# A change to a kernel

A Trainium2 kernel in raw Bass. Each change is traced through the code before it is run; then its result is given, and at the end why.

## The inputs

From the reference program:

~~~python
kernel_name = 'mk_xattn_ffn_d2_seqx_r4_9d0046'
~~~

The reference program's inputs, by name, type and shape:

~~~text
x: float32 [2, 512, 1024]
ctx_4096: float32 [2, 1024, 1024]
L0_xattn_wq: float32 [1024, 1024]
L0_xattn_wk: float32 [256, 1024]
L0_xattn_wv: float32 [256, 1024]
L0_xattn_wo: float32 [1024, 1024]
L0_xattn_ln_w: float32 [1024]
L0_ffn_W_base: float32 [1024, 1024]
L0_ffn_b_base: float32 [1024]
L0_ffn_W_router: float32 [8, 1024]
L0_ffn_A: float32 [8, 16, 1024]
L0_ffn_B: float32 [8, 1024, 16]
L1_xattn_Wq: float32 [1024, 4096]
L1_xattn_Wk: float32 [1024, 512]
L1_xattn_Wv: float32 [1024, 512]
L1_xattn_Wo: float32 [4096, 1024]
L1_ffn_A_w: float32 [512, 1024]
L1_ffn_B_w: float32 [1024, 512]
L1_ffn_Wq_w: float32 [16, 1024]
L1_ffn_keys: float32 [64, 16]
~~~

## The kernel

This version passes the check below. Parts that the changes do not touch are left out, as marked.

~~~python
from contextlib import ExitStack
import concourse.bass as bass
from concourse import mybir
F32 = mybir.dt.float32
F32R = mybir.dt.float32r
ALU = mybir.AluOpType
ACT = mybir.ActivationFunctionType
X = mybir.AxisListType.X
ds = bass.ds
P = 128
B, T, D = 2, 512, 1024
S = 1024
DC = D // P
TT = T // P
H0, KV0, HD0 = 32, 8, 32
R0 = H0 // KV0
H1, KV1, HD1 = 32, 4, 128
R1 = H1 // KV1
S1 = S + T
# ... lines 20 to 26 left out
SCALE0 = 1.0 / float(HD0) ** 0.5
# ... lines 28 to 41 left out
UT = C0 // 2
GT = R0 * UT
NT0 = KV0 * GT
NK0 = 3 * HD0
# ... lines 46 to 48 left out
NACC = 96
X_WO0, X_B0, X_WO1, X_BW = 0, 8, 9, 41
NA = 45
NDONE = 7 * 11
NEV = 40
SLOT_S, SLOT_C, SLOT_E, SLOT_V, SLOT_A, SLOT_F, NSLOT = 0, 2, 4, 6, 8, 12, 16
STAGE = ([SLOT_C, SLOT_C + 1, SLOT_E, SLOT_E + 1]
         + [SLOT_S, SLOT_S + 1, SLOT_E, SLOT_E + 1, SLOT_V, SLOT_V + 1, SLOT_C, SLOT_C + 1] * 2
         + [SLOT_A + i for i in range(4)] + [SLOT_F + i for i in range(4)])
NST = len(STAGE)
ST_K0, ST_K1, ST_V1, ST_KV1 = 0, 4, 12, 20
PT1 = 3
NPT = 3
# ... lines 62 to 68 stand in the diff
NDV = 33
def block_program(nc, x_in, ctxT, w_kv0, w_kv1, wq0, wo0, lnw, wbase, bbase, a0, b0, wr0,
                  wq1, wo1, aw, bw, wr1, keysT, out):
    ctx = ExitStack()
    with ctx:
        def sb(name, shape, dt, stack=ctx):
            return stack.enter_context(nc.sbuf_tensor(name, shape, dt))
        def sem(name):
# ... lines 77 to 83 stand in the diff
        act = sb("act", [P, DC, T], F32)
        xn = act[:, :, :].rearrange("p (t a) n -> p t (a n)", t=TT)
# ... lines 86 to 91 stand in the diff
        ah = sb("ah", [P, 2, T], F32R)
        al = sb("al", [P, 2, T], F32R)
        sgh, sgl = ah, al
        ident = sb("ident", [P, P], F32)
        lnw_sb = sb("lnw_sb", [P, DC], F32)
        wr0_raw = sb("wr0_raw", [P, DC, E0], F32)
        wr1_raw = sb("wr1_raw", [P, DC, RD1], F32)
        wrp = [sb(f"wrp{i}", [P, DC, RM], F32R) for i in range(2)]
        keys_sb = sb("keys_sb", [RM, E1], F32)
        neghalf = sb("neghalf", [P, TT], F32)
        stats = sb("stats", [P, TT, 12], F32)
        mv = sb("mv", [P, TT, 2], F32)
        halfsum = sb("halfsum", [P, TT, 2], F32)
        nmean = sb("nmean", [P, TT], F32)
        sqsum = sb("sqsum", [P, TT], F32)
        ve = sb("ve", [P, TT], F32)
        rstd = sb("rstd", [P, TT], F32)
        nmax = sb("nmax", [P, 2, TT], F32)
        rs = sb("rs", [P, 2, TT, R0], F32)
        rinv = sb("rinv", [P, 2, TT], F32)
        pv = sb("pv", [P, TT, 14], F32)
        m8 = sb("m8", [P, TT, 8], F32)
        rp = sb("rp", [P, TT, 8], F32)
        mr = sb("mr", [P, TT, 14], F32)
        ex0 = sb("ex0", [P, TT, E0], F32)
        comb = sb("comb", [P, TT, E0], F32)
# ... lines 118 to 123 stand in the diff
        with ExitStack() as part:
            ex = sb("ex", [P, RX0, 2 * T], F32, part)
        xh = sb("xh", [P, DC, T], F32R)
        xl = sb("xl", [P, DC, T], F32R)
        with ExitStack() as part:
            v0h = sb("v0h", [P, C0, KV0 * HD0], F32R, part)
            v0l = sb("v0l", [P, C0, KV0 * HD0], F32R, part)
            with ExitStack() as inner:
                ch = sb("ch", [P, DC, S], F32R, inner)
                cl = sb("cl", [P, DC, S], F32R, inner)
                craw = sb("craw", [P, 2, S], F32, inner)
                stx = sb("stx", [P, 4, T], F32R, inner)
            with ExitStack() as inner:
                kp = sb("kp", [P, 3, S], F32R, inner)
                qp = sb("qp", [P, 3, R0, T], F32R, inner)
                qh = sb("qh", [P, KV0, T], F32R, inner)
                ql = sb("ql", [P, KV0, T], F32R, inner)
                vx = sb("vx", [P, 2, C0, HD0], F32, inner)
                esum = sb("esum", [P, R0, 2 * T], F32, inner)
        with ExitStack() as part:
            e1 = sb("e1", [P, 2 * TT, S1], F32, part)
            qwh2 = sb("qwh2", [P, DC, P], F32R, part)
            qwl2 = sb("qwl2", [P, DC, P], F32R, part)
            ph1 = sb("ph1", [P, PT1, T], F32R, part)
            pl1 = sb("pl1", [P, PT1, T], F32R, part)
            k1h = sb("k1h", [P, S1], F32R, part)
            k1l = sb("k1l", [P, S1], F32R, part)
            v1h = sb("v1h", [P, C1, P], F32R, part)
            v1l = sb("v1l", [P, C1, P], F32R, part)
            q1h = sb("q1h", [P, 2, T], F32R, part)
            q1l = sb("q1l", [P, 2, T], F32R, part)
            rb1 = sb("rb1", [P, T], F32, part)
        with ExitStack() as part:
            bias_sb = sb("bias_sb", [P, D], F32, part)
            gwide0 = sb("gwide0", [P, TT, P], F32, part)
            logT = sb("logT", [RM, T], F32, part)
        with ExitStack() as part:
            sc1 = sb("sc1", [P, TT, E1], F32, part)
            sc2 = sb("sc2", [P, TT, E1], F32, part)
            sc3 = sb("sc3", [P, TT, E1], F32, part)
            ex1 = sb("ex1", [P, TT, E1], F32, part)
            m16 = sb("m16", [P, TT, 16], F32, part)
            q16T = sb("q16T", [RM, T], F32, part)
            gwide1 = sb("gwide1", [P, TT, N1], F32, part)
        ps = ctx.enter_context(nc.psum_tensor("ps", [P, 8, 512], F32))
# ... lines 169 to 173 left out
        OB0, RB0 = 6, 7
        st_bank = lambda c: 3 + c % 3
# ... lines 176 to 209 left out
        q_packed = [[sem(f"q_packed{i}{j}") for j in range(R0)] for i in range(2)]
# ... lines 211 to 213 left out
        m_stored = sem("m_stored")
        m_packed = [sem(f"m_packed{i}") for i in range(2)]
        vx_ready = sem("vx_ready")
        ones0_laid = sem("ones0_laid")
        ones_laid = sem("ones_laid")
        s0_ready = sem("s0_ready")
        mx0_done = sem("mx0_done")
        nm_hi = sem("nm_hi")
        nm_found = sem("nm_found")
        nm_less = sem("nm_less")
        nm_lo = sem("nm_lo")
        st_ready = sem("st_ready")
# ... lines 226 to 232 stand in the diff
        s_ready = sem("s_ready")
        mx_done = sem("mx_done")
        e_done = sem("e_done")
        rinv_done = sem("rinv_done")
        inv1_stored = sem("inv1_stored")
        rb1_landed = sem("rb1_landed")
        t_ready = sem("t_ready")
        p_hi = sem("p_hi")
        p_lo = sem("p_lo")
        p_used = sem("p_used")
        act_done = sem("act_done")
        ff_pe = sem("ff_pe")
# ... lines 245 to 250 left out
        dve_steps = sem("dve_steps")
# ... lines 252 to 254 left out
        block = ctx.enter_context(nc.Block())
        def G(b, w):
            return b * NG + (w + 1 + 2)
        def tile1(b, h, j, t):
            return b * NTILE + h * (R1 * TT) + (j * TT + t)
        def chunk1(b, h, j, c):
            return b * NCHUNK + h * (R1 * C1) + (j * C1 + c)
        def unit1(b, h, j):
            return b * NU + h * R1 + j
        def tile0(b, g, j, u):
            return b * NT0 + (g * GT + u * R0 + j)
        def chunk0(b, g, j, u, i):
# ... lines 267 to 272 stand in the diff
            return g == KV0 - 1 or (g == KV0 - 2 and u >= 2)
        def item0(b, g, k):
            return b * (KV0 * NI0) + (g * NI0 + k)
        def item_bank(g, k):
            n = g * NI0 + k
            return SB0 + n % 2 if n < NE0 else SB0 + (n - NE0) % 3
        def ahead0(g, i):
            places = [2 * i + 12, 2 * i + 13]
            return [(g + 1 + k // NI0, k % NI0) for k in places if g + 1 + k // NI0 < KV0]
        def early0(n):
            if n < 2 * GT:
                return [(0, n)]
            if n == 2 * GT + 3:
                return [(1, 0)]
            return [(1, n - 2 * GT - 4)] if n > 2 * GT + 4 else []
# ... lines 288 to 305 left out
        def stage(i):
# ... lines 307 to 311 left out
            if slot < SLOT_E:
                k = slot - SLOT_C
                return craw[:, k, 0:T].bitcast(F32R), craw[:, k, T:2 * T].bitcast(F32R)
# ... lines 315 to 321 left out
            if slot >= SLOT_F:
                k = slot - SLOT_F
                return e1[:, TT + k, 0:T].bitcast(F32R), e1[:, TT + k, T:2 * T].bitcast(F32R)
# ... lines 325 to 327 left out
        def _(sp):
            def wait(semaphore, value):
                sp.wait_ge(semaphore, value)
                sp.sem_inc(sp_steps, 1)
            sp.sem_inc(out_stored, 16)
            for b in range(B):
                def load_g(w, src, cols=D, extra=0, of=b):
                    wait(g_lo, of * NG + extra + (w + 1))
                    sp.dma_start(graw[:, w % 2, 0:cols], src).then_inc(g_landed[w % 2], 16)
                def load_q(u, src):
                    wait(q_lo, u + 1)
                    sp.dma_start(qraw[:, :, :], src).then_inc(q_landed, 16)
                def rows(w, c, lo=0, n=D):
                    return w[c * P:(c + 1) * P, lo:lo + n]
                def wq0_tile(g):
                    return wq0.rearrange("(c p) n -> p c n", p=P)[:, :, ds(g * P, P)]
                def wq1_tile(n):
                    return wq1.rearrange("(c p) n -> p c n", p=P)[:, :, ds(n * P, P)]
                def load_ctx(pas, c, of=b):
                    if c >= 2:
                        wait(ctx_lo, of * (2 * DC) + (pas * DC + c - 1))
                    sp.dma_start(craw[:, c % 2, :], ctxT[ds(of, 1), c * P:(c + 1) * P, :].rearrange("a p s -> p (a s)")).then_inc(ctx_landed[c % 2], 16)
                def load_x(t):
                    sp.dma_start(x[:, t, :], x_in[ds(b, 1), t * P:(t + 1) * P].rearrange("a p d -> p (a d)")).then_inc(x_landed[t], 16)
                if b > 0:
                    wait(out_stored, b * (TT * 16) + 16)
                    load_x(0)
                    load_x(1)
                for c in range(DC):
# ... lines 357 to 359 left out
                    if b == 0 and c == 1:
                        sp.dma_start(lnw_sb[:, :], lnw).then_inc(const_dma, 16)
                        sp.dma_start(wr0_raw[:, :, :], wr0.rearrange("(c p) e -> p c e", p=P)).then_inc(const_dma, 16)
                        sp.dma_start(wr1_raw[:, :, :], wr1.rearrange("(c p) e -> p c e", p=P)).then_inc(const_dma, 16)
                        wait(dve_c, 4)
                        for row in (0, RL):
                            sp.dma_start(keys_sb[row:row + RD1, :], keysT).then_inc(const_dma, 16)
                    if 2 <= c < 6 and (b == 0 or c >= 4):
                        load_x(c - 2)
                def store(i, acc, dst_h, dst_l):
                    wait(acc_evac, b * NACC + (acc + 2))
                    high, low = stage(i)
                    sp.dma_start(dst_h, high.bitcast(F32)).then_inc(st_done[STAGE[i]], 16)
                    sp.dma_start(dst_l, low.bitcast(F32)).then_inc(st_done[STAGE[i]], 16)
                def wait_stores(first, last):
                    for slot in sorted(set(STAGE[first:last])):
                        wait(*stored(b, max(i for i in range(first, last) if STAGE[i] == slot)))
                def k0_dst(part, i):
                    return k0s[ds(b, 1), part, (i // 2) * P:(i // 2 + 1) * P, (i % 2) * T:(i % 2 + 1) * T].rearrange("a p s -> p (a s)")
                def k1_dst(part, h, s0):
                    return k1s[ds(b, 1), part, h, :, s0:s0 + T].rearrange("a p s -> p (a s)")
                def v1_dst(part, c):
                    return v1s[ds(b, 1), part, c].rearrange("a p n -> p (a n)")
# ... lines 383 to 387 left out
                load_g(G_Q0 + 3, wq0_tile(3))
                def pack_k(g):
                    for r in range(3):
                        sp.dma_start(kp[r * HD0:(r + 1) * HD0, g % 3, :].bitcast(F32),
                                     k0s[ds(b, 1), r // 2, g * HD0:(g + 1) * HD0, :].rearrange("a p s -> p (a s)")).then_inc(k_packed[g % 2], 16)
                def pack_q(g, j):
                    for r in range(3):
                        sp.dma_start(qp[r * HD0:(r + 1) * HD0, g % 3, j, :].bitcast(F32),
                                     (qh, ql)[r % 2][j * HD0:(j + 1) * HD0, g, :].bitcast(F32)).then_inc(q_packed[g % 2][j], 16)
                def pack_max(g):
                    wait(nm_lo, b * KV0 + g + 1)
                    sp.dma_start(max0s[ds(b, 1), g].rearrange("a k (n t) -> n (a k) t", t=TT), nmp[:, :, :].bitcast(F32)).then_inc(m_stored, 16)
# ... lines 400 to 405 stand in the diff
                pack_k(1)
                wait(acc_evac, b * NACC + (A_Q0 + 2))
                for j in range(R0):
                    pack_q(0, j)
                load_g(G_Q0 + 4, wq0_tile(4))
                wait(acc_evac, b * NACC + (A_Q0 + 3))
                for j in range(R0):
                    pack_q(1, j)
                for g in range(5, KV0):
                    load_g(G_Q0 + g, wq0_tile(g))
                load_g(G_WO0, rows(wo0, 0))
                pack_max(0)
                load_g(G_WO0 + 1, rows(wo0, 1))
                wait(acc_evac, b * NACC + (A_Q0 + 9))
                for g in range(KV0):
                    if g + 2 < KV0:
                        if g > 0:
                            wait(st_ready, chunk0(b, g, 0, 0, 0))
# ... lines 424 to 437 stand in the diff
                    load_ctx(1, c - 2)
                load_ctx(1, 6)
                load_g(G_K1, rows(w_kv1, 0, 0, 512), 512)
                load_ctx(1, 7)
                for c in range(1, DC):
                    load_g(G_K1 + c, rows(w_kv1, c, 0, 512), 512)
                load_g(G_A0, a0.rearrange("(c p) n -> p c n", p=P))
                load_g(G_BASE, rows(wbase, 0))
                for i in range(8):
                    store(ST_K1 + i, A_K1 + i, k1_dst(0, i // 2, (i % 2) * T), k1_dst(1, i // 2, (i % 2) * T))
                    if i == 3:
                        load_g(G_BASE + 1, rows(wbase, 1))
# ... lines 450 to 454 left out
                def load_k1(h, lo, hi):
                    for part, dst in ((0, k1h), (1, k1l)):
                        sp.dma_start(dst[:, lo:hi].bitcast(F32), k1s[ds(b, 1), part, ds(h, 1), :, lo:hi].rearrange("a h p s -> p (a h s)")).then_inc(k1_landed, 16)
                def load_v1(h, lo, hi):
                    for part, dst in ((0, v1h), (1, v1l)):
                        sp.dma_start(dst[:, lo:hi, :].bitcast(F32), v1s[ds(b, 1), part, lo:hi, :, ds(h * HD1, HD1)].rearrange("a c p n -> p (a c) n")).then_inc(v1_landed, 16)
# ... lines 461 to 484 left out
                def load_wo1(h, c):
                    load_g(G_WO1 + c, wo1[ds(h * (R1 * HD1) + c * P, P), :], extra=h * DC)
                def store_inv1(u, j):
                    wait(rinv_done, u + 1)
                    sp.dma_start(inv1s[ds(u, 1), :].rearrange("a (p t) -> p (a t)", p=P), rinv[:, j % 2, :]).then_inc(inv1_stored, 16)
                def load_inv1(u):
                    wait(act_done, u + 1)
                    wait(inv1_stored, u * 16 + 16)
                    sp.dma_start(rb1[:, :], inv1s[ds(u, 1), :].to_broadcast([P, T])).then_inc(rb1_landed, 16)
                for h in range(KV1):
                    load_wo1(h, 0)
                    load_wo1(h, 1)
                    for j in range(R1):
# ... lines 498 to 503 left out
                        if j == R1 - 2 and h + 1 < KV1:
                            wait(s_ready, tile1(b, h + 1, 0, 0))
# ... lines 506 to 509 left out
                    if h + 1 < KV1:
                        wait(p_used, chunk1(b, h + 1, 0, 0) + NUSED)
# ... lines 512 to 519 left out
                if b + 1 < B:
                    wait(p_used, chunk1(b, KV1 - 1, R1 - 1, C1 - 1) + (1 + NUSED))
# ... lines 522 to 524 left out
                def store_out(t):
                    wait(acc_evac, b * NACC + (A_BW + 2 * t + 3))
                    sp.dma_start(out[ds(b, 1), t * P:(t + 1) * P].rearrange("a p d -> p (a d)"), x[:, t, :]).then_inc(out_stored, 16)
                store_out(0)
                for t in range(1, 3):
                    if b + 1 < B:
# ... lines 531 to 534 left out
            sp.wait_ge(out_stored, B * (TT * 16) + 16)
        @block.tensor
        def _(pe):
# ... lines 538 to 541 left out
            pe.sem_inc(g_used, 2)
            pe.sem_inc(p_used, NUSED)
            pe.sem_inc(qt_done, 1)
            for b in range(B):
                def wait_acc(n):
                    pe.wait_ge(acc_evac, b * NACC + (n + 1))
                def gemm(w0, extra, acc, chunks, before=None):
                    n = len(chunks)
                    for c in range(n):
                        s = (w0 + c) % 2
                        for wait in chunks[c][0]:
                            wait()
# ... lines 554 to 564 left out
                def evacuated(n, extra=0):
                    def wait(k):
                        pe.wait_ge(acc_evac, b * NACC + extra + (n + k + 2))
                    return wait
                def kv0_bank(c, s, k):
                    if k < 4:
                        w = slice((k // 2) * P, (k // 2 + 1) * P)
                        m = slice((k % 2) * T, (k % 2 + 1) * T)
# ... lines 573 to 589 left out
                def split_x(p):
                    def wait(c):
                        pe.wait_ge(xt_lo, b * (4 * DC) + (p * DC + c + 1))
                    return wait
# ... lines 594 to 637 left out
                def scores0(g, j, u):
                    if j == 0 and u == 0:
                        pe.wait_ge(m_packed[g % 2], b * (KV0 // 2 * 16) + (g // 2 + 1) * 16)
                    for i in range(2):
                        c, n = 2 * u + i, chunk0(b, g, j, u, i)
                        pe.wait_ge(exp0_done, n + 1)
                        pe.matmul(ps[:, st_bank(n - 2 * b * NT0), :], kp[0:NK0 + 2, g % 3, c * P:(c + 1) * P],
                                  qp[0:NK0 + 2, g % 3, j, :], start=True, stop=True).then_inc(st_ready, 1)
                def strip(j):
                    return slice(j * HD0, (j + 1) * HD0)
                def pv0(g, u, i):
                    first, last = u == 0 and i == 0, u == UT - 1 and i == 1
                    if first:
                        pe.wait_ge(vx_ready, b * KV0 + g + 1)
                        pe.wait_ge(ones0_laid, 1)
# ... lines 653 to 666 stand in the diff
                    pe.wait_ge(pair_added, R0 * (pair0(b, g, p) + 1))
# ... lines 668 to 674 stand in the diff
                                           start=p == 0 and i == 0, stop=p == 1 and i == 1, skip_group_check=True)
                    mm.then_inc(pair_used, 1)
                wait_acc(A_Q0 + 8)
                for g in range(KV0):
                    for i in range(GT):
                        u, j = divmod(i, R0)
                        scores0(g, j, u)
                        if g + 1 < KV0:
                            stream0(ahead0(g, i))
                        if g == KV0 - 2 and i == 15:
                            pair_sums(g, 0)
                        if j == R0 - 1 and (g > 0 or u > 0):
                            for half in range(2):
                                pv0(*((g, u - 1) if u > 0 else (g - 1, UT - 1)), half)
# ... lines 689 to 691 left out
                            pair_sums(g - 1, 1)
                for i in range(2):
                    pv0(KV0 - 1, UT - 1, i)
                def out_bank(sh, sl):
                    def bank(c, s, k):
                        w = slice((k // 2) * P, (k // 2 + 1) * P)
                        m = slice((k % 2) * 512, (k % 2 + 1) * 512)
                        return [(ps[:, k, :], sh(c)[:, w], sl(c)[:, w], gh[:, s, m], gl[:, s, m], True, True)]
                    return bank
                def split_act(i, extra=0):
                    return [lambda: pe.wait_ge(a_lo, b * NA + extra + (i + 1))]
                ring_bank = out_bank(lambda c: ah[:, c % 2, :], lambda c: al[:, c % 2, :])
                def output0_read(k):
# ... lines 705 to 711 stand in the diff
                    m = slice((k % 2) * T, (k % 2 + 1) * T)
                    return [(ps[:, k, :], gh[:, s, w], gl[:, s, w], ch[:, c, m], cl[:, c, m], True, True)]
                gemm(G_K1, 0, A_K1, [(ctx_chunk(1, c), k1_bank) for c in range(DC)], evacuated(A_WO0))
                transpose_x(1, evacuated(A_K1))
                def router(p):
                    for c in range(DC):
                        split_x(p)(c)
                        w = wrp[p // 2][:, c, :]
                        pe.matmul(ps[0:RM, ROUTER, :], w, xh[:, c, :], start=c == 0, stop=False)
                        mm = pe.matmul(ps[0:RM, ROUTER, :], w, xl[:, c, :], start=False, stop=c == DC - 1)
                    mm.then_inc(ff_pe, 1)
                router(1)
# ... lines 724 to 860 left out
        def _(sc):
            def hi(o, i, scale=1.0):
                return sc.activation(o, i, ACT.Copy, scale=scale)
            sc.sem_inc(e_done, 2)
            sc.sem_inc(exp0_done, 3)
            for b in range(B):
# ... lines 867 to 897 left out
                g_split(G_Q0)
                for k in range(8):
                    evac(k, stage(ST_K0 + k)[0] if k < 4 else v0h[:, 2 * k - 8:2 * k - 6, :].rearrange("p a n -> p (a n)"), F_KV0, G_KV0 + 7)
                g_split(G_Q0 + 1)
                xt_split(0)
                for i in range(ST_K0, ST_K1):
                    sc.wait_ge(*stored(b, i))
                for g in range(KV0):
                    sc.wait_ge(g_used, G(b, G_Q0 + g))
                    hi(qh[:, g, :], ps[:, g, :], SCALE0).then_inc(ev_hi, 1)
                    g_split(G_Q0 + g + 2)
                def q_evac(h, j, o, scale):
# ... lines 910 to 925 stand in the diff
                def p_split(n, bank, o, slot, slots):
# ... lines 927 to 941 stand in the diff
                    a_split(c, G_WO0 + c)
                    ctx_split(1, c - 2)
                ctx_split(1, 6)
                g_split(G_K1)
                ctx_split(1, 7)
                for c in range(1, DC):
                    g_split(G_K1 + c)
                g_split(G_A0)
                for k in range(8):
                    wait_slot(sc, b, ST_K1 + k)
                    evac(k, stage(ST_K1 + k)[0], F_K1, G_K1 + 7)
                g_split(G_BASE)
                xt_split(1)
                sc.wait_ge(ff_dve, b * NFD + 2)
                sc.activation(ex0[:, :, :], comb[:, :, :], ACT.Exp).then_inc(ff_act, 1)
                sc.wait_ge(g_used, G(b, G_A0))
                sc.copy(act[:, 1, :], ps[:, LOW0, :]).then_inc(ff_act, 1)
# ... lines 959 to 979 left out
                for h in range(KV1):
                    def exp1(j, t):
                        sc.wait_ge(mx_done, tile1(b, h, j, t) + 1)
                        k = s_bank(j, t)
                        sc.activation(e1[:, (j % 2) * TT + t, :], ps[:, k:k + 3, :].rearrange("p a n -> p (a n)"),
                                      ACT.Exp, bias=nmax[:, j % 2, t:t + 1], accum_out=rs[:, j % 2, t, 0:1]).then_inc(e_done, 1)
# ... lines 986 to 1024 left out
                for c in range(2, DC):
                    g_split(G_Z + c)
                    if c == 4:
                        sc.wait_ge(ff_dve, b * NFD + 6)
                        sc.activation(ex1[:, :, :], sc3[:, :, :], ACT.Exp).then_inc(ff_act, 1)
                    if c == 6:
                        sc.wait_ge(ff_pe, b * NFP + 6)
                        for k in range(ZB):
                            cp = sc.copy(act[:, ZB + k, :], ps[:, GATE1[k], :])
# ... lines 1034 to 1041 left out
        def _(po):
            po.sem_inc(g_lo, 2)
            po.sem_inc(q_lo, 1)
            po.memset(neghalf[:, :], -0.5).then_inc(pool_c, 1)
            po.memset(ones0[:, :], 1.0).then_inc(ones0_laid, 1)
            po.memset(ident[:, :], 0.0).then_inc(pool_c, 1)
            po.wait_ge(pool_c, 2)
            po.affine_select(out=ident[:, :], in_=ident[:, :], compare_op=ALU.not_equal, fill=1.0, base=0,
                             pattern=[[-1, P]], channel_multiplier=1).then_inc(const_ready, 1)
            for b in range(B):
                def lo(o, i, h):
                    return po.tensor_tensor(o, i, h.bitcast(F32), ALU.subtract)
                def g_split(w, extra=0):
                    po.wait_ge(g_hi, b * NG + extra + (w + 1))
# ... lines 1056 to 1058 left out
                def q_split(u):
                    po.wait_ge(q_hi, u + 1)
                    lo(qws[u % 2][1][:, :, :], qraw[:, :, :], qws[u % 2][0][:, :, :]).then_inc(q_lo, 1)
                def inv_root(i):
                    po.wait_ge(ln_dve, b * NLN + (i + 1))
                    po.tensor_tensor(rstd[:, :], ve[:, :], neghalf[:, :], ALU.pow).then_inc(ln_pool, 1)
                def ctx_split(pas, c):
                    if b == 0 and pas == 0 and c == 0:
                        return
                    if b == 0 and pas == 0 and c == 1:
                        po.wait_ge(ctx_lo, 1)
                        po.sem_inc(pool_steps, 1)
                    po.wait_ge(ctx_hi, b * (2 * DC) + (pas * DC + c + 1))
# ... lines 1072 to 1077 left out
                def lay_values(g):
                    if g > 1:
                        po.wait_ge(pv0_done, round0(b, g - 1, 0, 0))
                        po.sem_inc(pool_steps, 1)
                    own = slice(g * HD0, (g + 1) * HD0)
                    po.tensor_tensor(vx[:, g % 2, :, :], v0h[:, :, own].bitcast(F32), v0l[:, :, own].bitcast(F32), ALU.add).then_inc(vx_ready, 1)
                for w in range(G_Q0, G_Q0 + 4):
                    g_split(w)
                po.wait_ge(ev_hi, b * NEV + (V_Q0 + 1))
                po.sem_inc(pool_steps, 1)
                po.wait_ge(g_lo, G(b, G_Q0 + 3))
                po.sem_inc(pool_steps, 1)
                po.memset(kp[NK0:NK0 + 2, :, :].bitcast(F32), 1.0).then_inc(ones_laid, 1)
                po.wait_ge(ones_laid, b + 1)
                po.sem_inc(pool_steps, 1)
                lay_values(0)
                lay_values(1)
                for w in range(G_Q0 + 4, G_WO0 + 2):
                    g_split(w)
                def add_pair(g, p):
                    if pair0(b, g, p) > 0:
                        po.wait_ge(pair_used, pair0(b, g, p))
# ... lines 1100 to 1109 stand in the diff
                for g in range(KV0):
                    if 0 < g < KV0 - 1:
# ... lines 1112 to 1121 stand in the diff
                        scale0(KV0 - 1)
                    ctx_split(1, c - 2)
                ctx_split(1, 6)
                g_split(G_K1)
                ctx_split(1, 7)
                for c in range(1, DC):
                    g_split(G_K1 + c)
                    if c == 3:
                        inv_root(2)
                po.wait_ge(xn_ready, b * (4 * TT) + 2 * TT)
                po.wait_ge(bias_landed, b * 16 + 16)
                for t in range(TT):
                    add = po.tensor_tensor(x[:, t, :], x[:, t, :], bias_sb[:, :], ALU.add)
                add.then_inc(bias_added, 1)
# ... lines 1136 to 1142 left out
                for h in range(KV1):
# ... lines 1144 to 1146 left out
                    for c in range(R1):
                        g_split(G_WO1 + c, h * DC)
                        po.wait_ge(a_hi, b * NA + h * R1 + (X_WO1 + c + 1))
# ... lines 1150 to 1156 left out
        def _(v):
            v.sem_inc(p_lo, NPT)
            v.sem_inc(acc_evac, 1)
            v.sem_inc(act_done, 1)
            v.sem_inc(qt_lo, 1)
            v.sem_inc(mx0_done, 3)
# ... lines 1163 to 1175 left out
            for b in range(B):
                links = [0]
                def link(ins):
# ... lines 1179 to 1181 left out
                    v.sem_inc(dve_steps, 1)
# ... lines 1183 to 1196 left out
                def norm(p):
                    row_stats(x, p == 0)
                    v.tensor_scalar(ve[:, :], mv[:, :, 1], EPS, None, ALU.add).then_inc(ln_dve, 1)
# ... lines 1200 to 1209 left out
                    link(v.tensor_tensor(ve[:, :], ve[:, :], mv[:, :, 1], ALU.add))
                    v.tensor_scalar(ve[:, :], ve[:, :], EPS, None, ALU.add).then_inc(ln_dve, 1)
# ... lines 1212 to 1225 left out
                def add_banks(phase, w_last, ph_extra=0, w_extra=0):
                    for k in range(8):
                        wait_bank(v, b, phase, k, w_last, ph_extra, w_extra)
                        xs = x[:, k // 2, (k % 2) * 512:(k % 2 + 1) * 512]
                        v.tensor_tensor(xs, ps[:, k, :], xs, ALU.add).then_inc(acc_evac, 1)
                def add_last():
                    def center(t):
                        added(A_WO1 + 8 * (KV1 - 1) + 2 * t + 2)
                        v.sem_inc(dve_steps, 1)
                        v.tensor_scalar(nmean[:, t:t + 1], halfsum[:, t, 0:1], halfsum[:, t, 1:2], -1.0 / D, ALU.add, ALU.mult).then_inc(ln_mean, 1)
                    for k in range(8):
# ... lines 1237 to 1239 left out
                        v.scalar_tensor_tensor(out=xs, in0=ps[:, k, :], scalar=1.0, in1=xs, op0=ALU.mult, op1=ALU.add,
# ... lines 1241 to 1244 left out
                def norm_last():
                    v.wait_ge(ln_sq, b * TT + TT)
                    v.sem_inc(dve_steps, 1)
                    v.tensor_scalar(ve[:, :], sqsum[:, :], 1.0 / D, EPS, ALU.mult, ALU.add).then_inc(ln_dve, 1)
                    v.wait_ge(ln_pool, b * NLN + NLN)
                    for t in range(TT):
                        v.tensor_scalar(xn[:, t, :], x[:, t, :], nmean[:, t:t + 1], rstd[:, t:t + 1], ALU.add, ALU.mult).then_inc(xn_ready, 1)
# ... lines 1252 to 1264 left out
                def max0(g, k):
                    j, t, half = k // (2 * TT), k // 2 % TT, k % 2
                    v.wait_ge(s0_ready, b * (2 * NT0) + (g * 2 * GT + k + 1))
                    v.tensor_reduce(half0[:, j, t, half:half + 1], ps[:, item_bank(g, k), :], X, ALU.max).then_inc(mx0_done, 1)
                def join_max0(g):
                    v.wait_ge(mx0_done, item0(b, g, 2 * GT) + 3)
                    v.sem_inc(dve_steps, 1)
                    halves = half0[:, :, :, :].rearrange("p j t a -> p (j t) a")
                    high = nmp[:, 0:R0, :].rearrange("p j t -> p (j t)")
# ... lines 1274 to 1276 left out
                    v.sem_inc(dve_steps, 1)
                    v.tensor_reduce(nm0[:, :, 1], high.bitcast(F32).unsqueeze(2), X, ALU.max, negate=True).then_inc(nm_less, 1)
                    v.wait_ge(nm_found, b * KV0 + g + 1)
                    v.sem_inc(dve_steps, 1)
                    v.wait_ge(nm_less, b * KV0 + g + 1)
                    v.sem_inc(dve_steps, 1)
                    v.tensor_reduce(nmp[:, R0:2 * R0, :].rearrange("p j t -> p (j t)").bitcast(F32), nm0[:, :, :], X, ALU.add).then_inc(nm_lo, 1)
                def stream0(items):
                    for g, k in items:
                        max0(g, k)
                        if k == 2 * GT - 1:
# ... lines 1288 to 1294 left out
                def q_evac(i, j, o, scale, h):
                    v.wait_ge(qt_hi, i + 1)
                    scaled_lo(o, ps[:, q_bank(j), :], scale, h).then_inc(qt_lo, 1)
                def p_split(n, bank, o, h, slot):
                    v.wait_ge(p_hi, n + 1)
                    lo(o[:, slot, :], ps[:, bank, :], h[:, slot, :]).then_inc(p_lo, 1)
                def invert(u, o, i, exps):
                    v.wait_ge(e_done, exps)
                    v.reciprocal(o, i).then_inc(rinv_done, 1)
                def scale_out(u, o, rb, n):
                    v.wait_ge(p_used, n + (1 + NUSED))
                    v.wait_ge(rb1_landed, u * 16 + 16)
# ... lines 1307 to 1325 stand in the diff
                invert0(KV0 - 1)
                for c in range(2, DC):
                    a_split(c, X_WO0 + c)
                add_banks(F_WO0, G_WO0 + 7)
                added(A_WO0 + 8)
                norm(1)
                for k in range(8):
                    evac(k, V_K1 + k, *reversed(stage(ST_K1 + k)))
                xt_split(1)
                v.wait_ge(ff_pe, b * NFP + 1)
                v.tensor_copy(logT[:, :], ps[0:RM, ROUTER, :]).then_inc(ff_dve, 1)
                v.wait_ge(ff_pe, b * NFP + 2)
                routed = ps[:, ROUTED, :].rearrange("p (t e) -> p t e", t=TT)
                link(v.tensor_copy(comb[:, :, :], routed[:, :, 0:E0]))
                link(v.tensor_tensor(comb[:, :, :], routed[:, :, RL:RL + E0], comb[:, :, :], ALU.add))
                link(v.tensor_reduce(t4[:, 0, :], comb[:, :, :], X, ALU.max))
                v.tensor_tensor(comb[:, :, :], comb[:, :, :], t4[:, 0, :].unsqueeze(2).to_broadcast([P, TT, E0]), ALU.subtract).then_inc(ff_dve, 1)
                v.wait_ge(ff_act, b * NFA + 1)
                link(v.tensor_reduce(t4[:, 1, :], ex0[:, :, :], X, ALU.add))
                link(v.reciprocal(t4[:, 2, :], t4[:, 1, :]))
                link(v.tensor_tensor(pv[:, :, 0:E0], ex0[:, :, :], t4[:, 2, :].unsqueeze(2).to_broadcast([P, TT, E0]), ALU.mult))
# ... lines 1347 to 1349 left out
                v.tensor_tensor(t4[:, 3, :], m8[:, :, 0], m8[:, :, 1], ALU.add)
# ... lines 1351 to 1354 left out
                v.reciprocal(t4[:, 0, :], t4[:, 3, :])
                link(v.tensor_tensor(ex0[:, :, :], mr[:, :, 0:E0], pv[:, :, 0:E0], ALU.not_equal))
                link(v.tensor_tensor(comb[:, :, :], ex0[:, :, :], pv[:, :, 0:E0], ALU.mult))
                link(v.scalar_tensor_tensor(out=comb[:, :, :], in0=comb[:, :, :], scalar=GAIN0, in1=t4[:, 0, :].unsqueeze(2).to_broadcast([P, TT, E0]),
                                            op0=ALU.mult, op1=ALU.mult))
                v.tensor_copy(gwide0[:, :, :].rearrange("p t (e r) -> p (t e) r", r=RK0),
                              comb[:, :, :].rearrange("p t e -> p (t e)").unsqueeze(2).to_broadcast([P, TT * E0, RK0])).then_inc(ff_dve, 1)
# ... lines 1362 to 1426 left out
                v.tensor_tensor(sc3[:, :, :], sc1[:, :, :], m16[:, :, 0:1].to_broadcast([P, TT, E1]), ALU.subtract).then_inc(ff_dve, 1)
                v.wait_ge(ff_act, b * NFA + 3)
                link(v.tensor_tensor(sc1[:, :, :], ex1[:, :, :], sc2[:, :, :], ALU.mult))
                link(v.tensor_reduce(t4[:, 0, :], sc1[:, :, :], X, ALU.add))
                link(v.reciprocal(t4[:, 1, :], t4[:, 0, :]))
                link(v.scalar_tensor_tensor(out=sc1[:, :, :], in0=sc1[:, :, :], scalar=GAIN1, in1=t4[:, 1, :].unsqueeze(2).to_broadcast([P, TT, E1]),
                                            op0=ALU.mult, op1=ALU.mult))
                v.tensor_copy(gwide1[:, :, :].rearrange("p t (e r) -> p (t e) r", r=RK1),
                              sc1[:, :, :].rearrange("p t e -> p (t e)").unsqueeze(2).to_broadcast([P, TT * E1, RK1])).then_inc(ff_dve, 1)
# ... lines 1436 to 1448 left out
def _layout(np, a):
    t = lambda w: np.ascontiguousarray(w.T)
    return {
        "x_in": a["x"],
        "ctxT": np.ascontiguousarray(a["ctx_4096"].transpose(0, 2, 1)),
        "w_kv0": np.concatenate([a["L0_xattn_wk"].T, a["L0_xattn_wv"].T], axis=1),
# ... lines 1455 to 1470 left out
def kernel(**inputs):
# ... lines 1472 to 1477 left out
    for name, a in _layout(_np, {k: _np.asarray(v) for k, v in inputs.items()}).items():
        a = _np.ascontiguousarray(a)
        arrays[f"in_{name}_dram"] = a
        args.append(nc.dram_tensor(f"in_{name}_dram", a.shape, _mybir.dt.from_np(a.dtype), kind="ExternalInput").ap())
    args.append(nc.dram_tensor("out_0_dram", (B, T, D), _mybir.dt.float32, kind="ExternalOutput").ap())
# ... lines 1483 to 1485 left out
~~~

## The check

Each version is built for the chip and then run in the instruction-level simulator with its race detector on. The run must end, and the outputs must be finite and agree with the reference within bounds. A version can fail by a data race, a semaphore race, a deadlock, NaN or inf, wrong values, a read of memory that it has not written, or a refusal by the build. The simulator fills memory that was never written with NaN and refuses most reads of bytes that still belong to an earlier tile. The race detector takes semaphore waits and drains, with what follows from them, as order. Queue order serves between TensorE's matmuls and transposes, except in the row-tile case below; on another engine it does not order a compute instruction's write after an earlier compute instruction's read, whatever the distance. It also counts as data races, when nothing orders them, two engines on one PSUM bank and 32-partition quadrant, reads included; two matmuls from different row tiles of one tiling mode into one bank and quadrant; and two Pool instructions in which different Q7 cores both read or both write the same 16 partitions, the cores being counted from each operand's start partition. A wait on an engine's compute instruction covers its earlier compute instructions. Most reads of SBUF or PSUM bytes last written under another tensor's name are refused, padding included.

## Change 1, to the kernel above

~~~diff
--- before.py
+++ after.py
@@ -62,7 +62,7 @@
 NUSED = 4
 KVL = 8 * 16
 LAG1 = 2
-RX0 = 8
+RX0, RE0 = 8, 11
 NI0 = 2 * GT
 NE0 = 44
 NPAIR = 2 * (KV0 - 2) + 1
@@ -77,7 +77,9 @@
             return ctx.enter_context(nc.semaphore(name))
         k0s = nc.dram_tensor("k0s", [B, 2, KV0 * HD0, S], F32).ap()
         k1s = nc.dram_tensor("k1s", [B, 2, KV1, P, S1], F32).ap()
+        sum0s = nc.dram_tensor("sum0s", [B, KV0, R0 * T], F32).ap()
         max0s = nc.dram_tensor("max0s", [B, KV0, 2 * R0, T], F32).ap()
+        inv0s = nc.dram_tensor("inv0s", [B, KV0, R0 * T], F32).ap()
         inv1s = nc.dram_tensor("inv1s", [B * H1, T], F32).ap()
         v1s = nc.dram_tensor("v1s", [B, 2, C1, P, KV1 * HD1], F32).ap()
         x = sb("x", [P, TT, D], F32)
@@ -86,6 +88,8 @@
         graw = sb("graw", [P, 2, D], F32)
         gh = sb("gh", [P, 2, D], F32R)
         gl = sb("gl", [P, 2, D], F32R)
+        with ExitStack() as part:
+            more0 = sb("more0", [P, RE0 - RX0, 2 * T], F32, part)
         qraw = sb("qraw", [P, DC, P], F32)
         qwh = sb("qwh", [P, DC, P], F32R)
         qwl = sb("qwl", [P, DC, P], F32R)
@@ -118,6 +122,9 @@
         half0 = sb("half0", [P, R0, TT, 2], F32)
         nm0 = sb("nm0", [P, R0 * TT, 2], F32)
         nmp = sb("nmp", [P, 2 * R0, TT], F32R)
+        row0 = sb("row0", [P, T], F32)
+        sum0 = sb("sum0", [P, R0 * T // P], F32)
+        inv0 = sb("inv0", [P, R0 * T // P], F32)
         rb0 = sb("rb0", [P, T], F32)
         ones0 = sb("ones0", [P, HD0], F32)
         t4 = sb("t4", [P, 4, TT], F32)
@@ -226,7 +233,12 @@
         exp0_done = sem("exp0_done")
         pv0_done = sem("pv0_done")
         o0_free = sem("o0_free")
+        row0_out = sem("row0_out")
+        sum0_stored = sem("sum0_stored")
+        sum0_landed = sem("sum0_landed")
         inv0_done = sem("inv0_done")
+        inv0_stored = sem("inv0_stored")
+        rb0_landed = sem("rb0_landed")
         pair_added = sem("pair_added")
         pair_used = sem("pair_used")
         act0_done = sem("act0_done")
@@ -267,6 +279,11 @@
             return 2 * tile0(b, g, j, u) + i
         def round0(b, g, u, i):
             return b * (KV0 * C0) + g * C0 + 2 * u + i
+        def room0(g, j, u):
+            n = (g * GT + u * R0 + j) % RE0
+            if n < RX0:
+                return ex[:, n, :]
+            return more0[:, n - RX0, :]
         def pair0(b, g, p):
             return b * NPAIR + 2 * g + p
         def direct0(g, u):
@@ -400,6 +417,23 @@
                     wait(m_stored, (b * KV0 + g + 1) * 16)
                     sp.dma_start(qp[NK0:NK0 + 2, g % 3, :, :].rearrange("r j n -> r (j n)").bitcast(F32),
                                  max0s[ds(b, 1), g].rearrange("a (r j) n -> (a r) (j n)", r=2)).then_inc(m_packed[g % 2], 16)
+                def store_sums(g):
+                    wait(row0_out, b * KV0 + g + 1)
+                    for j in range(R0):
+                        sp.dma_start(sum0s[ds(b, 1), g, j * T:(j + 1) * T], row0[j * HD0:j * HD0 + 1, :]).then_inc(sum0_stored, 16)
+                def load_sums(g):
+                    wait(sum0_stored, (b * KV0 + g + 1) * 64)
+                    sp.dma_start(sum0[:, :], sum0s[ds(b, 1), g, :].rearrange("a (p n) -> (a p) n", p=P)).then_inc(sum0_landed, 16)
+                def store_inverses(g):
+                    wait(inv0_done, b * KV0 + g + 1)
+                    sp.dma_start(inv0s[ds(b, 1), g, :].rearrange("a (p n) -> (a p) n", p=P), inv0[:, :]).then_inc(inv0_stored, 16)
+                def load_inverses(g):
+                    wait(inv0_stored, (b * KV0 + g + 1) * 16)
+                    if g > 0:
+                        wait(act0_done, b * KV0 + g)
+                    for j in range(R0):
+                        sp.dma_start(rb0[j * HD0:(j + 1) * HD0, :],
+                                     inv0s[ds(b, 1), g, j * T:(j + 1) * T].to_broadcast([HD0, T])).then_inc(rb0_landed, 16)
                 wait_stores(ST_K0, ST_K1)
                 wait(acc_evac, b * NACC + (A_KV0 + 9))
                 pack_k(0)
@@ -424,14 +458,24 @@
                         pack_k(g + 2)
                         for j in range(R0):
                             pack_q(g + 2, j)
+                    if g > 0:
+                        store_sums(g - 1)
+                        load_sums(g - 1)
+                        store_inverses(g - 1)
                     if g + 1 < KV0:
                         pack_max(g + 1)
-                    else:
+                    if g > 0:
+                        load_inverses(g - 1)
+                    if g + 1 == KV0:
                         load_g(G_WO0 + 2, rows(wo0, 2))
                         load_g(G_WO0 + 3, rows(wo0, 3))
                 wait(pv0_done, round0(b, KV0 - 1, UT - 1, 1) + 1)
                 load_ctx(1, 0)
                 load_ctx(1, 1)
+                store_sums(KV0 - 1)
+                load_sums(KV0 - 1)
+                store_inverses(KV0 - 1)
+                load_inverses(KV0 - 1)
                 sp.dma_start(bias_sb[:, :], bbase.rearrange("(a d) -> a d", a=1).to_broadcast([P, D])).then_inc(bias_landed, 16)
                 for c in range(4, DC):
                     load_g(G_WO0 + c, rows(wo0, c))
@@ -653,14 +697,14 @@
                         if b * KV0 + g > 0:
                             pe.wait_ge(o0_free, b * KV0 + g)
                     if first and direct0(g, u):
-                        pe.wait_ge(inv0_done, b * KV0 + g)
+                        pe.wait_ge(row0_out, b * KV0 + g)
                     pe.wait_ge(exp0_done, chunk0(b, g, R0 - 1, u, i) + 4)
                     for j in range(R0):
-                        e = ex[:, (tile0(b, g, j, u) - b * NT0) % RX0, i * T:(i + 1) * T]
+                        e = room0(g, j, u)[:, i * T:(i + 1) * T]
                         mm = pe.matmul(ps[strip(j), OB0, :], vx[:, g % 2, 2 * u + i, :], e, start=first, stop=last, skip_group_check=True)
                     if direct0(g, u):
                         for j in range(R0):
-                            e = ex[:, (tile0(b, g, j, u) - b * NT0) % RX0, i * T:(i + 1) * T]
+                            e = room0(g, j, u)[:, i * T:(i + 1) * T]
                             mm = pe.matmul(ps[strip(j), RB0, :], ones0[:, :], e, start=first, stop=last, skip_group_check=True)
                     mm.then_inc(pv0_done, 1)
                 def pair_sums(g, p):
@@ -668,7 +712,7 @@
                     if p == 0:
                         pe.wait_ge(ones0_laid, 1)
                         if b * KV0 + g > 0:
-                            pe.wait_ge(inv0_done, b * KV0 + g)
+                            pe.wait_ge(row0_out, b * KV0 + g)
                     for i in range(2):
                         for j in range(R0):
                             mm = pe.matmul(ps[strip(j), RB0, :], ones0[:, :], esum[:, j, i * T:(i + 1) * T],
@@ -705,7 +749,7 @@
                     if k == OB0:
                         pe.wait_ge(o0_free, b * KV0 + KV0)
                     if k == RB0:
-                        pe.wait_ge(inv0_done, b * KV0 + KV0)
+                        pe.wait_ge(row0_out, b * KV0 + KV0)
                 gemm(G_WO0, 0, A_WO0, [(split_act(X_WO0 + c), ring_bank) for c in range(DC)], output0_read)
                 def k1_bank(c, s, k):
                     w = slice((k // 2) * P, (k // 2 + 1) * P)
@@ -910,16 +954,16 @@
                     sc.wait_ge(qt_done, head1(b, h, j) + 2)
                     hi(o, ps[:, q_bank(j), :], scale).then_inc(qt_hi, 1)
                 def exp0(g, j, u):
-                    n = tile0(b, g, j, u) - b * NT0
-                    row = g * UT + u - 2
-                    if row >= 0:
+                    user = g * GT + u * R0 + j - RE0
+                    if user >= 0:
+                        row, head = divmod(user, R0)
                         sc.wait_ge(pv0_done, round0(b, *divmod(row, UT), 1) + 1)
-                    if row >= 0 and not direct0(*divmod(row, UT)):
-                        sc.wait_ge(pair_added, R0 * pair0(b, row // UT, row % UT // 2) + j + 1)
+                        if not direct0(*divmod(row, UT)):
+                            sc.wait_ge(pair_added, R0 * pair0(b, row // UT, row % UT // 2) + head + 1)
                     for i in range(2):
                         c = chunk0(b, g, j, u, i)
                         sc.wait_ge(st_ready, c + 1)
-                        sc.activation(ex[:, n % RX0, i * T:(i + 1) * T], ps[:, st_bank(c - 2 * b * NT0), :], ACT.Exp).then_inc(exp0_done, 1)
+                        sc.activation(room0(g, j, u)[:, i * T:(i + 1) * T], ps[:, st_bank(c - 2 * b * NT0), :], ACT.Exp).then_inc(exp0_done, 1)
                 def out0(g):
                     sc.wait_ge(pv0_done, round0(b, g, UT - 1, 1) + 1)
                     sc.copy(act[:, g, :], ps[:, OB0, :]).then_inc(o0_free, 1)
@@ -927,15 +971,26 @@
                     sc.wait_ge(t_ready, n + 1)
                     sc.wait_ge(p_used, n + (1 + NUSED - slots))
                     hi(o[:, slot, :], ps[:, bank, :]).then_inc(p_hi, 1)
+                def sums0(g):
+                    if direct0(g, UT - 1):
+                        sc.wait_ge(pv0_done, round0(b, g, UT - 1, 1) + 1)
+                    else:
+                        sc.wait_ge(pair_used, pair0(b, g, 1) + 1)
+                    if b * KV0 + g > 0:
+                        sc.wait_ge(sum0_stored, (b * KV0 + g) * 64)
+                    sc.copy(row0[:, :], ps[:, RB0, :]).then_inc(row0_out, 1)
                 for g in range(KV0):
                     for i in range(GT):
                         exp0(g, i % R0, i // R0)
                         if i == 4 and g > 0:
                             out0(g - 1)
+                        if g > 0 and i == 8:
+                            sums0(g - 1)
                 for t in range(2):
                     sc.wait_ge(act0_done, b * KV0 + t + 1)
                     a_split(t, G_WO0 + t)
                 out0(KV0 - 1)
+                sums0(KV0 - 1)
                 for c in range(2, DC):
                     g_split(G_WO0 + c)
                     sc.wait_ge(act0_done, b * KV0 + c + 1)
@@ -1100,10 +1155,9 @@
                         po.sem_inc(pool_steps, 1)
                     for j in range(R0):
                         po.wait_ge(exp0_done, chunk0(b, g, j, 2 * p + 1, 1) + 4)
-                        one, two = [ex[:, (tile0(b, g, j, u) - b * NT0) % RX0, :] for u in (2 * p, 2 * p + 1)]
-                        po.tensor_tensor(esum[:, j, :], one, two, ALU.add).then_inc(pair_added, 1)
+                        po.tensor_tensor(esum[:, j, :], room0(g, j, 2 * p), room0(g, j, 2 * p + 1), ALU.add).then_inc(pair_added, 1)
                 def scale0(g):
-                    po.wait_ge(inv0_done, b * KV0 + g + 1)
+                    po.wait_ge(rb0_landed, (b * KV0 + g + 1) * 64)
                     po.sem_inc(pool_steps, 1)
                     po.wait_ge(o0_free, b * KV0 + g + 1)
                     po.tensor_tensor(act[:, g, :], act[:, g, :], rb0[:, :], ALU.mult).then_inc(act0_done, 1)
@@ -1112,10 +1166,10 @@
                         lay_values(g + 1)
                     if g < KV0 - 1:
                         add_pair(g, 0)
+                    if g < KV0 - 2:
+                        add_pair(g, 1)
                     if g > 0:
                         scale0(g - 1)
-                    if g < KV0 - 2:
-                        add_pair(g, 1)
                 for c in range(2, DC):
                     g_split(G_WO0 + c)
                     if c == 2:
@@ -1307,19 +1361,13 @@
                     v.tensor_tensor(o.rearrange("p (t n) -> p t n", t=TT), ps[:, PVB, :].rearrange("p (t n) -> p t n", t=TT),
                                     rb.rearrange("p (n t) -> p t n", t=TT), ALU.mult).then_inc(act_done, 1)
                 def invert0(g):
-                    if direct0(g, UT - 1):
-                        v.wait_ge(pv0_done, round0(b, g, UT - 1, 1) + 1)
-                    else:
-                        v.wait_ge(pair_used, pair0(b, g, 1) + 1)
-                    v.sem_inc(dve_steps, 1)
-                    if g > 0:
-                        v.wait_ge(act0_done, b * KV0 + g)
-                    v.reciprocal(rb0[:, :], ps[:, RB0, :]).then_inc(inv0_done, 1)
+                    v.wait_ge(sum0_landed, (b * KV0 + g + 1) * 16)
+                    v.reciprocal(inv0[:, :], sum0[:, :]).then_inc(inv0_done, 1)
                 for g in range(KV0):
                     for i in range(GT):
                         if g + 1 < KV0:
                             stream0(ahead0(g, i))
-                        if g > 0 and i == (4 if direct0(g - 1, UT - 1) else 8):
+                        if g > 0 and i == 13:
                             invert0(g - 1)
                 for t in range(2):
                     a_split(t, X_WO0 + t)
~~~

### Trace

1. The hunks, in order.
- Constants: RE0 = 11 beside RX0 = 8.
- DRAM scratch: `sum0s`, `inv0s`.
- SBUF: `more0` [P,3,1024] in a closed stack before `qraw`; `row0` (2048 B), `sum0` and `inv0` (64 B each).
- Semaphores: `row0_out`, `sum0_stored`, `sum0_landed`, `inv0_stored`, `rb0_landed`.
- `room0`: tile index mod 11, in `ex` or `more0`.
- SP: `store_sums`, `load_sums`, `store_inverses`, `load_inverses`, called for g-1 in the g loop and for KV0-1 after it.
- PE: operands through `room0`; the three waits that free bank RB0 (7) move from `inv0_done` to `row0_out`.
- ScalarE: `exp0` guard by a distance of 11; new `sums0`, at `i == 8` and after the loop.
- Pool: `add_pair` through `room0`; `scale0` waits on `rb0_landed`; `add_pair(g, 1)` before `scale0(g - 1)`.
- DVE: `invert0` becomes a reciprocal of `sum0` into `inv0`, at `i == 13`.

2. Constants by hand: C0 = 8 (S/P), UT = 4, R0 = 4, GT = 16, KV0 = 8. A row is 4 tiles, a group 4 rows. A tile has two chunks.

3. Space. `more0` is 3 * 1024 * 4 = 12288 B. `qraw`, `qwh`, `qwl` are 4096 B each, 12288 B together, so it lies exactly over them. New lasting growth is 2048 + 64 + 64 = 2176 B. Widths RM, RD1, E1 stand in lines left out, so the total cannot be formed.

4. Does `more0` collide with the layer 1 query weights? `load_q` uses `wq1_tile`, a layer 1 weight. Its printed definitions place its use in layer 1; its calls are left out. In the next batch, `exp0` waits on `st_ready` from PE, whose queue by then is past its earlier work. Each tile of `more0` is written by `exp0` before PE or Pool reads it. The call lines are missing, so nothing is charged here.

5. Does the 11-room ring protect its tiles? Tile 11: user 0, row 0, head 0, wait `pv0_done` of round (0,0,1)+1 = 2, and `pair_added` 1. Tile 14: user 3, row 0, head 3, `pair_added` 4. Tile 15: user 4, row 1, head 0, `pv0_done` 4. Last tile 127: user 116, row 29, group 7, direct, so `pv0_done` only. Each old reader (PE rounds, Pool add) is covered. The `more0` index n - 8 gives 0 to 2. Closed by `if not direct0(*divmod(row, UT))` with `head + 1`.

6. Can that guard stall the ring? Tile 4r+11 needs PE round row r. PE issues row r after the scores of tile 4r+7, which need exponentials only to tile 4r+6 (`exp0_done` starts at 3). Exponentials to 4r+10 need at most row r-1. No cycle from this wait.

7. The small DMAs. `store_sums(g)` sends four [1,512] rows from partitions 0, 32, 64, 96, count 64 per group, and `load_sums` waits (b*8+g+1)*64, a full count. `load_sums` writes 16 words per partition. `store_inverses` waits on `inv0_done`, and `load_inverses` waits a full 16 per group before reading DRAM. The Trainium skill's DMA page asks for exactly such waits on the completion semaphore between dependent DMAs. All four rb0 loads sum to 64, which `scale0` awaits in full.

8. Reuse of those buffers. `row0` is rewritten only after `sum0_stored` reaches (b*8+g)*64. `sum0` for g is loaded after SP has waited for `inv0_done` of g-1. `inv0` is rewritten after `sum0_landed`, issued behind SP's wait on `inv0_stored`. `rb0` waits on `act0_done` for g > 0. The copy into `row0` is a ScalarE PSUM read and SBUF write, both allowed; the reciprocal is SBUF to SBUF.

9. Who frees RB0 now? Only `sc.copy(row0[:, :], ps[:, RB0, :]).then_inc(row0_out, 1)`. The semaphore is new, so no unchanged line can raise it. In group g this instruction for g-1 stands after `exp0` of i = 8, because of `if g > 0 and i == 8`.

10. Middle trip, g = 3. `sums0(2)` waits `pair_used` for pair (2,1). PE's `pair_sums(2, 1)` sits in partly left-out lines. The old DVE code met the same `pair_used` wait at i = 8, and PE could then stream only about three more score items, so that call has to lie near i = 9 or before. Scores of tile 9 need chunk 16, the first chunk of tile 8, which precedes `sums0`. Question of a stall for g = 3: the exact line is hidden, but nothing printed closes a cycle.

11. Last group, g = 7. The rounds are direct here: `return g == KV0 - 1 or ...`. PE at i = 7 has u = 1, j = 3. It issues `scores0(7, 3, 1)`, the stream call is skipped, and `if j == R0 - 1 and (g > 0 or u > 0)` calls `pv0(7, 0, 0)`. There first is true and `direct0(7, 0)` is true, so PE meets `pe.wait_ge(row0_out, b * KV0 + g)`, in batch 0 a wait for 7.

12. Value of `row0_out` at that moment. `sums0(0)` to `sums0(5)` ran in groups 1 to 6, giving 6. The seventh is `sums0(6)`, in ScalarE group 7 after i = 8. Its own condition is already met: `direct0(6, 3)` is true and PE did row (6,3) at group 7, i = 3. What matters is whether ScalarE can reach it.

13. ScalarE must first finish `exp0(7, 0, 2)`, tile i = 8. Its line is `sc.wait_ge(st_ready, c + 1)` with c = chunk0(0,7,0,2,0) = 2 * (112 + 8) = 240, so `st_ready` 241. Through PE's i = 7, scores for tiles 0 to 119 give `st_ready` 240. Chunk 240 is issued by `scores0(7, 0, 2)` at PE i = 8, behind the stopped `pv0`.

14. Could another path break this? PE is one instruction stream and cannot issue a later matmul past its wait. ScalarE is likewise strict FIFO and `sums0(6)` is written behind that exponential. `out0(6)` at i = 4 is early enough, so `o0_free` is satisfied and not the obstacle. The old code put the direct-group inversion on DVE at i = 4, independent of ScalarE's position; the new placement at 8 drops that distinction. The cycle stands: PE waits for `row0_out` 7, ScalarE waits for `st_ready` 241.

15. Remaining places. SP stops at `store_sums(6)`, DVE at `invert0(6)` or an earlier wait, Pool in its scaling: consequences only. The Pool reorder moves `add_pair(g, 1)` ahead of the DMA-dependent `scale0`, which removes a dependence of the pair adds on the inverses. RB0 reads by ScalarE in groups 1 to 6 are ordered behind `pair_used`, or `pv0_done` for direct groups, and before the next group's writes by `row0_out`.

16. Weighing. The printed checks of buffers, counts and operands give no race or illegal operand; the space total stays open with small growth. The wait cycle in group 7 of batch 0 is certain on every schedule, since both sides are fixed by program order. The forecast is a hang at i = 7 on PE against i = 8 on ScalarE.

Verdict before the run: it deadlocks (chance of passing: 3 in 100).

### Result

The version deadlocked.

~~~text
DeadlockException: Deadlock detected!
simulate(): machine quiescent with 19 timeline(s) still parked — deadlock:
  core 0 I-23811: parked on SemWait { wait: SyncWait { sync_type: semaphore, id: 178, ant_name: Some("st_ready"), wait_mode: sem_ge_imm, wait_value: Some(241), wait_reg: None }, receive_overhead_ns: 8 }
  core 0 I-29197: parked on SemWait { wait: SyncWait { sync_type: semaphore, id: 187, ant_name: Some("rb0_landed"), wait_mode: sem_ge_imm, wait_value: Some(448), wait_reg: None }, receive_overhead_ns: 8 }
  core 0 I-30850: parked on SemWait { wait: SyncWait { sync_type: semaphore, id: 184, ant_name: Some("sum0_landed"), wait_mode: sem_ge_imm, wait_value: Some(112), wait_reg: None }, receive_overhead_ns: 7 }
[cut]
~~~

## Trying a fix

Steps 11 to 14 found this: `st_ready` 241 is ScalarE's wait in `exp0(7, 0, 2)`, ahead of `sums0(6)`. `rb0_landed` 448 (`scale0(6)`) and `sum0_landed` 112 (`invert0(6)`) are consequences; PE's line is cut. Reading direct sums at i = 4 restores the old distinction.

~~~diff
--- before.py
+++ after.py
@@ -985,5 +985,5 @@
                         if i == 4 and g > 0:
                             out0(g - 1)
-                        if g > 0 and i == 8:
+                        if g > 0 and i == (4 if direct0(g - 1, UT - 1) else 8):
                             sums0(g - 1)
                 for t in range(2):
~~~

Only group 7 moves. Its `sums0(6)` needs PE's round from i = 3 and `sum0_stored` 384, which needs no progress in group 7. Thus `row0_out` reaches 7 before `pv0(7, 0, 0)` at i = 7 needs it. No buffer, count or space changes. The tail and batch 1 were not reached, so a hidden race in the layer 1 overlay is the main remaining risk; the printed order shows none. Chance of passing: 87 in 100.

The patched version passed the check.

The pass confirms that `sums0(6)` after tile 4 breaks the cycle, and that the tail, batch 1, the layer 1 overlay and the space total stand up to the check; the patched version was not run on a chip. It cures the fault: the wait and its increment stay, and only the program order in group 7 changes. No part of the change is given up.

## Why change 1 failed

The deciding rule comes from the code: an engine executes its waits in program order, so an increment written behind a wait cannot help to satisfy that wait. Before the change DVE freed bank 7, at `i = 4` after a direct group, and DVE did not stand behind the exponentials of group 7. A chip would hang too, likely to a timeout (not run); the Trainium skill's page on debugging hangs names unsatisfiable semaphore waits as a cause.

The trace in hindsight. The forecast of the trace was right. Steps 11 to 13 decided it and hold: chunk 240 and the score increments agree with `st_ready` 241 in the message, and the count of `row0_out` follows from the printed code, since PE's line is cut.

Step 10 rested on a guess about where `pair_sums(g - 1, 1)` stands, since its condition is left out; the patched version keeps 8 for the groups summed by pairs and passes, which settles that doubt. Step 4 left open the unseen calls of `load_q` against `more0`, and step 3 the space total; the patched version settles both for the check. Step 15 left DVE's stop open; `sum0_landed` 112 fixes it at `invert0(6)`.

To carry over. When the instruction that frees a PSUM bank moves to an engine that also consumes PE's stream, compare its place in that engine's order with PE's wait for it, separately for each variant of group, including the last group whose first write to the bank comes earlier.
